# A change to a kernel

A Trainium2 kernel in raw Bass. Each change is traced through the code before it is run; then its result is given, and at the end why.

## The inputs

The reference program's inputs, by name, type and shape:

~~~text
x: float32 [8, 256, 256]
ctx_1024: float32 [8, 77, 256]
L0_attn_W_qkv: float32 [256, 768]
L0_attn_W_proj: float32 [256, 256]
L0_attn_b_proj: float32 [256]
L0_xattn_wq: float32 [256, 256]
L0_xattn_bq: float32 [256]
L0_xattn_wk: float32 [256, 256]
L0_xattn_bk: float32 [256]
L0_xattn_wv: float32 [256, 256]
L0_xattn_bv: float32 [256]
L0_xattn_wo: float32 [256, 256]
L0_xattn_bo: float32 [256]
L0_ffn_Wg: float32 [8, 256]
L0_ffn_W1: float32 [8, 682, 256]
L0_ffn_W2: float32 [8, 682, 256]
L0_ffn_W3: float32 [8, 256, 682]
L1_attn_ln_gamma: float32 [256]
L1_attn_ln_beta: float32 [256]
L1_attn_Wq: float32 [256, 1024]
L1_attn_Wk: float32 [256, 1024]
L1_attn_Wv: float32 [256, 1024]
L1_attn_Wo: float32 [1024, 256]
L1_xattn_Wv: float32 [16, 16]
L1_xattn_Wk: float32 [16, 16]
L1_xattn_Wq: float32 [16, 16]
L1_xattn_Wo: float32 [256, 256]
L1_xattn_bo: float32 [256]
L1_ffn_Wr: float32 [8, 256]
L1_ffn_W1: float32 [8, 1024, 256]
L1_ffn_b1: float32 [8, 1024]
L1_ffn_W2: float32 [8, 256, 1024]
L1_ffn_b2: float32 [8, 256]
~~~

## The kernel

This version passes the check below. Parts that the changes do not touch are left out, as marked.

~~~python
from contextlib import ExitStack
import concourse.bass as bass
from concourse import mybir
P = 128
ALU = mybir.AluOpType
ACT = mybir.ActivationFunctionType
AX = mybir.AxisListType
F32 = mybir.dt.float32
BF16 = mybir.dt.bfloat16
I32 = mybir.dt.int32
U32 = mybir.dt.uint32
B, S, D = 8, 256, 256
SC = 77
HEADS = 16
QT_N = S // P
DT = D // P
TILES = B * QT_N
# ... lines 18 to 20 left out
NB = 4
HALF_WINDOW = 64
MASKED = -1.0e30
EXPERTS = 8
TOP = 2
REGION = TILES
SPARES = QT_N * TOP + 1
TABLE_BLOCKS = EXPERTS * REGION + SPARES
TOKENS = B * S
TOKEN, GATE, FIRST_EXPERT, ROW = D, D + 1, D + 3, D + 4
def count(per_batch, b, j):
    return (b + 1) * per_batch + j + 1
def attention(nc, name, env, dh, windowed=False, cross=False, affine=None, q_scale=1.0,
# ... lines 34 to 36 left out
    X, ident, identb, neg_half, eps = env["X"], env["ident"], env["identb"], env["neg_half"], env["eps"]
    wmask = env.get("wmask")
# ... lines 39 to 41 left out
    G = 2 if cross else 1
# ... lines 43 to 46 left out
    first_key = (0, HALF_WINDOW) if windowed else (0, 0)
# ... lines 48 to 52 left out
    NT = NG // GP
    NF_OUT = NT + 1
    NV = 1 if cross else S // P
# ... lines 56 to 73 left out
    plan = {}
    start = 2
    if cross:
        plan = {1: [("f", ("ct", 0))], 2: [("f", ("xt", 0))], 3: [("f", qev[0]), ("k", kev[0])], 4: [("k", kev[1])],
                6: [("k", kev[2])]}
    else:
        plan[start] = [("f", ("xt", 0))]
# ... lines 81 to 87 left out
    with ExitStack() as stack:
        def sb(n, shape, dt=F32):
            return stack.enter_context(nc.sbuf_tensor(f"{name}_{n}", shape, dt))
        used = []
        def sem(n):
            used.append(nc.alloc_semaphore(f"{name}_{n}"))
            return used[-1]
        ps_s = stack.enter_context(nc.psum_tensor(f"{name}_ps_s", [P, 2, 512], F32))
        ps_t = stack.enter_context(nc.psum_tensor(f"{name}_ps_t", [P, 2, 512], F32))
        ps_o = stack.enter_context(nc.psum_tensor(f"{name}_ps_o", [P, 512], F32))
        RING = 1 if route else 2
        ps_f = stack.enter_context(nc.psum_tensor(f"{name}_ps_f", [P, RING, 512], F32))
        ps_r = stack.enter_context(nc.psum_tensor(f"{name}_ps_r", [P, 512], F32)) if route else None
        ps_k = stack.enter_context(nc.psum_tensor(f"{name}_ps_k", [P, 512], F32))
        stats = sb("stats", [P, QT_N, 6])
        mv = sb("mv", [P, QT_N, 2])
        veps = sb("veps", [P, QT_N])
        rstd = sb("rstd", [P, QT_N])
        carrier = sb("carrier", [P, 1])
        xn = sb("xn", [P, QT_N, D])
        xt = sb("xt", [P, DT, S])
# ... lines 109 to 111 left out
        k_m = [sb(f"k_m{i}", [P, HEADS, keys]) for i in range(2)]
        v_w = dv if dh == 16 else dh
        v_s = [sb(f"v_s{i}", [P, NV, HEADS, v_w]) for i in range(2)]
        pitch = S + HALF_WINDOW if windowed else width
        prob = sb("prob", [P, NB, QT_N * G, pitch])
# ... lines 117 to 121 left out
        o_t = sb("o_t", [P, NT, S])
        stats_done, var_done, rstd_done, xn_done = sem("stats"), sem("var"), sem("rstd"), sem("xn")
# ... lines 124 to 126 left out
        scores_done, max_done = sem("scores"), sem("max")
        exp_done, rtot_done, norm_done = sem("exp"), sem("rtot"), sem("norm")
        turned, turned_free = sem("turned"), [sem("turned_free0"), sem("turned_free1")]
# ... lines 130 to 133 left out
        bias_done, veps_done, carried = sem("bias"), sem("veps"), sem("carried")
# ... lines 135 to 139 left out
            index, index_f = sb("index", [P, QT_N, 8], U32), sb("index_f", [P, QT_N, TOP])
# ... lines 141 to 179 left out
        with nc.Block() as block:
# ... lines 181 to 530 left out
            def _(eng):
# ... lines 532 to 596 left out
                def tail(b, par):
                    if route:
# ... lines 599 to 603 left out
                        eng.wait_ge(scattered[1], (B // 2 + 1) * 64)
                run(step, front, tail, eng)
            @block.tensor
            def _(eng):
                for s, n in ((front_done, NF), (keys_done, NK), (scores_done, NU), (turned, NU), (out_done, NO)):
                    eng.sem_inc(s, n)
                if route:
                    eng.sem_inc(r_filled, 3)
# ... lines 612 to 627 left out
                def front_event(nb, par, ev):
# ... lines 629 to 632 left out
                    if ev[0] == "xt":
                        eng.wait_ge(xn_done, count(QT_N, nb, QT_N - 1))
# ... lines 635 to 643 left out
                    elif ev[0] == "q":
                        eng.wait_ge(front_free, count(NF, nb, f_at[("xt", 0)]))
                        for cc in range(per_bank):
                            ins = project(bank[:, cc * S:(cc + 1) * S], wq, (ev[1] * per_bank + cc) * P, P, xt)
                    else:
                        eng.wait_ge(front_free, count(NF, nb, f_at[("xt", 0)]))
# ... lines 650 to 658 left out
                def key_event(nb, par, ev):
# ... lines 660 to 663 left out
                    else:
                        eng.wait_ge(front_free, count(NF, nb, f_at[("xt", 0)]))
# ... lines 666 to 675 left out
                def scores(nb, par, j):
                    eng.wait_ge(exp_done, count(NU, nb, j - 2))
                    c = j * G // hpc
                    last_k = c if cross else c // per_bank
                    eng.wait_ge(keys_free, count(NK, nb, last_k))
                    eng.wait_ge(front_free, count(NF, nb, f_at[("q", c // per_bank)]))
                    for q in range(QT_N):
                        n = G * width
                        out = ps_s[:, j % 2, q * n:(q + 1) * n]
                        k0 = first_key[q]
                        h = head_of(j * G)
                        rhs = k_m[par][:, h:h + 3:2, :] if cross else k_m[par][:, h, k0:k0 + width]
                        ins = eng.matmul(out, q_t[par][:, c, q * P:(q + 1) * P], rhs, start=True, stop=not windowed)
                        if windowed:
                            ins = eng.matmul(out, identb[:, :], wmask[:, q, :], start=False, stop=True)
                    ins.then_inc(scores_done, 1)
                def turn(b, par, j):
# ... lines 693 to 705 left out
                    ins.then_inc(turned, 1)
                def values(b, par, g):
# ... lines 708 to 744 left out
                def step_values(kind, b, par, i):
                    if kind != "first" and i % UG == 0 and i >= UG:
                        values(b, par, i // UG - 1)
                    if kind in ("mid", "last") and i == 0:
                        values(b - 1, 1 - par, NG - 1)
                def route_step(b, par, i):
                    if not route or i not in (3, 4, 6):
                        return
                    e = (3, 4, 6).index(i)
                    eng.wait_ge(r_emptied, count(3, b, e - 1))
                    if e == 0:
                        eng.wait_ge(r_xn_done, count(1, b, 0))
                        for c in range(DT):
                            for q in range(QT_N):
                                ins = eng.transpose(ps_r[:, c * S + q * P:c * S + (q + 1) * P],
                                                    xr[:, par, q, c * P:(c + 1) * P], ident[:, :])
                    elif e == 1:
# ... lines 762 to 764 left out
                                                 route["wr"][:, t, :], start=(t == 0), stop=(t == DT - 1))
                    else:
                        eng.wait_ge(both_done, count(1, b, 0))
                        w = QT_N * EXPERTS
                        for a, m in enumerate((route["before"], route["ones"])):
                            ins = eng.matmul(ps_r[:, a * w:(a + 1) * w], m[:, :], both[:, :, :].rearrange("p q e -> p (q e)"),
                                             start=True, stop=True)
                    ins.then_inc(r_filled, 1)
                def tail(b, par):
                    values(b, par, NG - 1)
                    projection(b)
                    for i in range(NU):
                        route_step(b, par, i)
                def projection(b):
                    eng.wait_ge(out_free, count(NF_OUT, b, NT - 1))
                    for q in range(QT_N):
                        for g in range(NT):
                            ins = eng.matmul(ps_o[:, q * D:(q + 1) * D], o_t[:, g, q * P:(q + 1) * P], wo[:, g, :],
# ... lines 783 to 788 stand in the diff
    X, ident, neg_half, eps = env["X"], env["ident"], env["neg_half"], env["eps"]
    gamma, beta = affine
    DH = 64
    QUAD = 4
    STEPS = HEADS // QUAD
    RING = 2 * QUAD
    KT = S // P
    FIRST = ["x", "q0", "k0"]
    REST = ["k1", "q1", "v0", "v1", "v2", "v3", "q2"]
    PLAN = [[[(0, "k2")], [(-1, "o0")], [(-1, "o1")], []],
            [[(1, "x"), (0, "q3")], [(0, "k3")], [(1, "q0")], []],
            [[(1, "k0")], [(1, "k1")], [(1, "q1")], [(1, "v0")]],
            [[(1, "v1")], [(1, "v2")], [(1, "v3")], [(1, "q2")]]]
    steps = [(b, s) for b in range(B) for s in range(STEPS)]
    def plan(b, s, k):
        return [(b + n, e) for n, e in PLAN[s][k] if 0 <= b + n < B]
    events = [(0, e) for e in FIRST + REST] + [e for b, s in steps for k in range(QUAD) for e in plan(b, s, k) if e[1][0] != "o"]
    at = {ev: g for g, ev in enumerate(events)}
    on_scalar = [e[0] in "xq" for _, e in events]
    with ExitStack() as stack:
        def sb(n, shape, dt=F32):
            return stack.enter_context(nc.sbuf_tensor(f"{name}_{n}", shape, dt))
        used = []
        def sem(n):
            used.append(nc.alloc_semaphore(f"{name}_{n}"))
            return used[-1]
        ps_s = stack.enter_context(nc.psum_tensor(f"{name}_ps_s", [P, QUAD, 512], F32))
        ps_t = stack.enter_context(nc.psum_tensor(f"{name}_ps_t", [P, 512], F32))
        ps_o = stack.enter_context(nc.psum_tensor(f"{name}_ps_o", [P, 512], F32))
        ps_f = stack.enter_context(nc.psum_tensor(f"{name}_ps_f", [P, 2, 512], F32))
        stats, mv = sb("stats", [P, QT_N, 6]), sb("mv", [P, QT_N, 2])
        veps, rstd = sb("veps", [P, QT_N]), sb("rstd", [P, QT_N])
        xn, xt = sb("xn", [P, QT_N, D]), [sb(f"xt{i}", [P, DT, S]) for i in range(2)]
        q_t = [sb(f"q_t{i}", [P, HEADS // 2, S]) for i in range(2)]
        k_t = [sb(f"k_t{i}", [P, HEADS // 2, S]) for i in range(2)]
        v_s = [sb(f"v_s{i}", [P, KT, HEADS, DH]) for i in range(2)]
        prob = sb("prob", [P, RING, QT_N, S])
        nmax, total, rtot = (sb(n, [P, RING, QT_N]) for n in ("nmax", "total", "rtot"))
        prob_t = [sb(f"prob_t{i}", [P, QUAD, 512]) for i in range(2)]
        o_t = [sb(f"o_t{i}", [P, HEADS // 2, S]) for i in range(2)]
        stats_done, var_done, veps_done, rstd_done, xn_done = (sem(n) for n in ("stats", "var", "veps", "rstd", "xn"))
        made = sem("made")
        taken_scalar, taken_vector = sem("taken_scalar"), sem("taken_vector")
        scores_done, max_done, exp_done = sem("scores"), sem("max"), sem("exp")
        rtot_done, norm_done, turned = sem("rtot"), sem("norm"), sem("turned")
        even_out, odd_out = sem("even_out"), sem("odd_out")
        values_done, o_out = sem("values"), sem("o_out")
        projected, added = sem("projected"), sem("added")
# ... lines 837 to 847 left out
        with nc.Block() as block:
            @block.vector
            def _(eng):
                def norm(b, part):
                    tiles = range(b * QT_N, (b + 1) * QT_N)
                    if part == 0:
                        eng.wait_ge(x_back[b], 16)
                        for q, t in enumerate(tiles):
                            eng.bn_stats(stats[:, q, :], X[:, t, :]).then_inc(stats_done, 1)
                        eng.wait_ge(stats_done, (b + 1) * QT_N)
                        for q in range(QT_N):
                            ins = eng.bn_aggr(mv[:, q, :], stats[:, q, :])
                        ins.then_inc(var_done, 1)
                    else:
                        eng.wait_ge(rstd_done, b + 1)
                        if b:
                            eng.wait_ge(made, at[b - 1, "x"] + 1)
                        for q, t in enumerate(tiles):
                            ins = eng.tensor_scalar(xn[:, q, :], X[:, t, :], mv[:, q, 0:1], rstd[:, q:q + 1], ALU.subtract, ALU.mult)
                        ins.then_inc(xn_done, 1)
                def take(b, e):
                    if e[0] not in "kv":
                        return
                    g, n = at[b, e], int(e[1])
                    eng.wait_ge(made, g + 1)
                    if e[0] == "k":
                        dst = k_t[b % 2][:, 2 * n:2 * n + 2, :]
                        src = ps_f[:, g % 2, :].rearrange("p (c s) -> p c s", c=2)
                    else:
                        dst = v_s[b % 2][:, n // 2, n % 2 * 8:n % 2 * 8 + 8, :]
                        src = ps_f[:, g % 2, :].rearrange("p (h d) -> p h d", d=DH)
                    eng.tensor_copy(dst, src).then_inc(taken_vector, 1)
                def maximum(b, s, k):
                    j = head(b, s, k)
                    eng.wait_ge(scores_done, j + 1)
                    src = ps_s[:, k, :].rearrange("p (q s) -> p q s", q=QT_N)
                    eng.tensor_reduce(nmax[:, j % RING, :], src, AX.X, ALU.max, negate=True).then_inc(max_done, 1)
                def totals(b, s, pair):
                    j = head(b, s, 2 * pair)
                    eng.wait_ge(exp_done, j + 2)
                    eng.reciprocal(rtot[:, j % RING:j % RING + 2, :], total[:, j % RING:j % RING + 2, :]).then_inc(rtot_done, 1)
                def turned_out(b, s, k):
                    eng.wait_ge(turned, head(b, s, k) + 1)
                    eng.tensor_copy(prob_t[s % 2][:, k, :], ps_t[:, :]).then_inc(even_out, 1)
                def add_projection(b):
                    eng.wait_ge(projected, b + 1)
                    xb = X[:, b * QT_N:(b + 1) * QT_N, :]
                    eng.tensor_tensor(xb, xb, ps_o[:, :].rearrange("p (q d) -> p q d", q=QT_N), ALU.add).then_inc(added, 1)
# ... lines 896 to 929 left out
            def _(eng):
                def take(b, e):
                    if e[0] not in "xq":
                        return
                    g = at[b, e]
                    eng.wait_ge(made, g + 1)
                    src = ps_f[:, g % 2, :].rearrange("p (c s) -> p c s", c=2)
                    if e == "x":
                        for c in range(DT):
                            ins = eng.activation(xt[b % 2][:, c, :], src[:, c, :], ACT.Identity, bias=beta[:, c:c + 1], scale=gamma[:, c:c + 1])
                    else:
                        n = int(e[1])
                        ins = eng.activation(q_t[b % 2][:, 2 * n:2 * n + 2, :], src, ACT.Copy, scale=q_scale)
                    ins.then_inc(taken_scalar, 1)
                def exponentials(b, s, k):
                    j = head(b, s, k)
                    eng.wait_ge(max_done, j + 1)
# ... lines 947 to 949 left out
                    ins.then_inc(exp_done, 1)
                def out(b, s):
                    eng.wait_ge(values_done, nth(b, s))
                    eng.activation(o_t[b % 2][:, 2 * s:2 * s + 2, :], ps_o[:, :].rearrange("p (c s) -> p c s", c=2), ACT.Copy).then_inc(o_out, 1)
                def turned_out(b, s, k):
                    eng.wait_ge(turned, head(b, s, k) + 1)
                    eng.activation(prob_t[s % 2][:, k, :], ps_t[:, :], ACT.Copy).then_inc(odd_out, 1)
# ... lines 957 to 987 left out
                def spread(b):
                    eng.wait_ge(var_done, b + 1)
                    eng.tensor_tensor(veps[:, :], mv[:, :, 1], eps[:, 0:QT_N], ALU.add).then_inc(veps_done, 1)
                    eng.wait_ge(veps_done, b + 1)
                    eng.tensor_tensor(rstd[:, :], veps[:, :], neg_half[:, 0:QT_N], ALU.pow).then_inc(rstd_done, 1)
# ... lines 993 to 1039 left out
                def scores(b, s):
                    taken(eng, (b, f"q{s}"))
                    taken(eng, (b, f"k{s}"))
                    for pair in range(2):
                        j = head(b, s, 2 * pair)
                        if j >= QUAD:
                            eng.wait_ge(exp_done, j - QUAD + 2)
                        for q in range(QT_N):
                            for k in range(2):
                                rows = slice(k * DH, (k + 1) * DH)
                                ins = eng.matmul(ps_s[:, 2 * pair + k, q * S:(q + 1) * S], q_t[b % 2][rows, 2 * s + pair, q * P:(q + 1) * P],
                                                 k_t[b % 2][rows, 2 * s + pair, :], start=True, stop=True)
                                if q == QT_N - 1:
                                    ins.then_inc(scores_done, 1)
# ... lines 1054 to 1063 left out
                def values(b, s):
                    n = nth(b, s)
                    eng.wait_ge(even_out, 2 * n)
                    eng.wait_ge(odd_out, 2 * n)
                    if s == 0:
                        taken(eng, (b, "v3"))
                        if b:
                            eng.wait_ge(added, b)
                    if n > 1:
                        eng.wait_ge(o_out, n - 1)
                    for pair in range(2):
                        for c in range(KT):
                            for k in range(2):
                                ins = eng.matmul(ps_o[k * DH:(k + 1) * DH, pair * S:(pair + 1) * S], v_s[b % 2][:, c, 4 * s + 2 * pair + k, :],
                                                 prob_t[s % 2][:, 2 * pair + k, c * S:(c + 1) * S], start=(c == 0), stop=(c == KT - 1))
                    ins.then_inc(values_done, 1)
# ... lines 1080 to 1108 left out
LISTED = MAX_BLOCKS + 2
def expert_weights(nc, stack, name, columns, tiles, wa, wd, b1=None, b2=None):
    def sb(n, shape):
        return stack.enter_context(nc.sbuf_tensor(f"{name}_{n}", shape, F32))
# ... lines 1113 to 1129 left out
    def tb(n, shape, dt=F32):
# ... lines 1131 to 1153 left out
        linked(eng.tensor_tensor_scan(cum_f[:, 1:EXPERTS + 1], env["ones"][:, 0:EXPERTS], blocks_f[:, :], 0.0,
                                      ALU.mult, ALU.add))
        eng.tensor_copy(base_i[:, :], cum_f[:, :])
        linked(eng.tensor_scalar(blocks_f[:, :], blocks_f[:, :], -1.0, float(REGION), ALU.mult, ALU.add))
        shape = [P, LISTED, EXPERTS - 1]
# ... lines 1159 to 1172 left out
def moe(nc, name, env, gated, weights, listed, route=None, afterwards=None):
    ident = env["ident"]
    CHUNKS = 3 if gated else 4
    n_w = weights["loads"]
    used = list(listed["sems"])
    def sem(n):
        used.append(nc.alloc_semaphore(f"{name}_{n}"))
        return used[-1]
# ... lines 1181 to 1186 left out
    with ExitStack() as inner:
        def tb(n, shape, dt=F32):
            return inner.enter_context(nc.sbuf_tensor(f"{name}_{n}", shape, dt))
# ... lines 1190 to 1193 left out
        ps_y = inner.enter_context(nc.psum_tensor(f"{name}_ps_y", [P, 512], F32))
# ... lines 1195 to 1197 left out
        rows = tb("rows", [P, ROW])
# ... lines 1199 to 1202 left out
        turn, carried = tb("turn", [P, 1]), sem("carried")
# ... lines 1204 to 1211 left out
        cleared, through = sem("cleared"), sem("through")
        def experts_loop(eng, body, after=None):
# ... lines 1214 to 1229 left out
        with nc.Block() as block:
# ... lines 1231 to 1254 left out
            def _(eng):
                eng.dma_start(table[(TABLE_BLOCKS - 1) * P:TABLE_BLOCKS * P, :], route["zero"][:, 0, :]).then_inc(y_stored, 16)
                eng.wait_ge(route["kept"], 16 * B)
                eng.memset(turn[:, :], 0.0).then_inc(carried, 1)
                def carry(n):
                    eng.wait_ge(carried, n + 1)
                    eng.tensor_tensor(turn[:, :], env["eps"][:, 0:1], env["eps"][:, 0:1], ALU.add).then_inc(carried, 1)
                def body(n, par, pair, place, e):
                    eng.wait_ge(y_done, count(1, n, 0))
                    carry(n)
                    eng.indirect_dma_start(route["sums"], bass.IndirectOffsetOnAxis(ap=token[:, 0:1], axis=0), y[:, :], None,
                                           bounds_check=TOKENS - 1, oob_is_err=False, compute_op=ALU.add).then_inc(y_stored, 16)
                experts_loop(eng, body)
                last = eng.value_load(base_i[0:1, EXPERTS:EXPERTS + 1], min_val=EXPERTS, max_val=MAX_BLOCKS)
                eng.wait_ge(y_stored, (last + 1) * 16)
                carry(last)
# ... lines 1271 to 1342 left out
            def _(eng):
                if gated:
                    eng.sem_inc(hid_done, CHUNKS)
                    eng.memset(hid[:, CHUNKS - 1, P:2 * P], 0.0).then_inc(cleared, 1)
                    eng.wait_ge(cleared, 1)
                eng.sem_inc(y_done, 1)
                eng.sem_inc(about_taken, 1)
# ... lines 1350 to 1353 left out
                def take_about(n):
                    eng.wait_ge(rows_landed, (n + 1) * 16)
                    eng.tensor_copy(about[:, :], rows[:, D:ROW]).then_inc(about_taken, 1)
# ... lines 1357 to 1381 left out
                def body(n, par, pair, place, e):
# ... lines 1383 to 1393 left out
                    if not gated:
                        linked(eng.tensor_tensor(plain_y[:, :], made, b_down[par][:, :], ALU.add), n, 2)
                        made = plain_y[:, :]
                    eng.tensor_scalar(y[:, :], made, gate[:, 0:1], None, ALU.mult).then_inc(y_done, 1)
                experts_loop(eng, body)
    nc.clear_and_free_semaphores(used)
    nc.all_engine_barrier()
OUT_NAME = "out_0_dram"
def decoder(nc, a):
    with ExitStack() as stack:
        def sb(n, shape, dt=F32):
            return stack.enter_context(nc.sbuf_tensor(n, shape, dt))
        def sem(n):
            return nc.alloc_semaphore(n)
        X = sb("X", [P, TILES, D])
        ident, identb = sb("ident", [P, P]), sb("identb", [P, P], BF16)
        hmask16, hmask64 = sb("hmask16", [P, 8]), sb("hmask64", [P, 2])
        wmask = sb("wmask", [P, QT_N, S - HALF_WINDOW], BF16)
        neg_half, eps = sb("neg_half", [P, QT_N]), sb("eps", [P, QT_N])
        env = dict(X=X, ident=ident, identb=identb, hmask16=hmask16, hmask64=hmask64, wmask=wmask, neg_half=neg_half, eps=eps)
        before, ones = sb("before", [P, P]), sb("ones", [P, P])
        numbers, regions = sb("numbers", [P, LISTED]), sb("regions", [P, EXPERTS])
        env.update(ones=ones, numbers=numbers, regions=regions)
        zero = sb("zero", [P, 1, ROW])
        row_numbers, from_end = sb("row_numbers", [P, TABLE_BLOCKS]), sb("from_end", [P, TILES])
        env.update(row_numbers=row_numbers)
        taken = [sb(f"taken{i}", [P, EXPERTS]) for i in range(2)]
        wq0, wk0, wv0 = sb("wq0", [P, DT, D]), sb("wk0", [P, DT, D]), sb("wv0", [P, DT, D])
        wo0, bo0 = sb("wo0", [P, DT, D]), sb("bo0", [P, D])
# ... lines 1423 to 1431 left out
        consts, cleared, x_first, x_rest = sem("consts"), sem("cleared"), sem("x_first"), sem("x_rest")
        w0_landed, w1_landed, w3_landed = sem("w0_landed"), sem("w1_landed"), sem("w3_landed")
        wr_landed, ln_landed = sem("wr_landed"), sem("ln_landed")
        bias_scaled, zeroed = sem("bias_scaled"), sem("zeroed")
        kept, x_back = [sem(f"kept{i}") for i in range(2)], [sem(f"x_back{b}") for b in range(B)]
        table = nc.dram_tensor("expert_table", [ROWS, ROW], F32, kind="Internal").ap()
        sums0 = nc.dram_tensor("sums0", [TOKENS, D], F32, kind="Internal").ap()
# ... lines 1439 to 1441 left out
        with nc.Block() as block:
            @block.vector
            def _(eng):
                for m in (wq3, wk3, wv3):
                    eng.memset(m[:, :, :], 0.0).then_inc(cleared, 1)
                eng.memset(zero[:, :, :], 0.0).then_inc(cleared, 1)
            @block.gpsimd
            def _(eng):
# ... lines 1450 to 1454 left out
                for m in (ident, identb):
                    linked(eng.memset(m[:, :], 0.0))
                    linked(eng.affine_select(out=m[:, :], in_=m[:, :], compare_op=ALU.not_equal, fill=1.0, base=0,
                                             pattern=[[-1, P]], channel_multiplier=1))
                for m, w in ((hmask16, 16), (hmask64, 64)):
                    linked(eng.memset(m[:, :], 1.0))
                    linked(eng.affine_select(out=m[:, :], in_=m[:, :], compare_op=ALU.is_ge, fill=0.0, base=0,
                                             pattern=[[-w, P // w]], channel_multiplier=1))
                    linked(eng.affine_select(out=m[:, :], in_=m[:, :], compare_op=ALU.is_ge, fill=0.0, base=w - 1,
                                             pattern=[[w, P // w]], channel_multiplier=-1))
                linked(eng.memset(wmask[:, :, :], 0.0))
                for q in range(QT_N):
                    apart = q * (P - HALF_WINDOW)
                    m = wmask[:, q, :]
                    for sign in (1, -1):
                        linked(eng.affine_select(out=m, in_=m, compare_op=ALU.is_ge, fill=MASKED,
                                                 base=HALF_WINDOW - sign * apart, pattern=[[sign, S - HALF_WINDOW]],
                                                 channel_multiplier=-sign))
# ... lines 1473 to 1475 left out
                linked(eng.affine_select(out=before[:, :], in_=ones[:, :], compare_op=ALU.is_gt, fill=0.0,
                                         base=0, pattern=[[1, P]], channel_multiplier=-1))
                linked(eng.iota(numbers[:, :], pattern=[[1, LISTED]], base=0, channel_multiplier=0,
                                allow_small_or_imprecise_dtypes=True))
                linked(eng.iota(row_numbers[:, :], pattern=[[P, TABLE_BLOCKS]], base=0, channel_multiplier=1,
                                allow_small_or_imprecise_dtypes=True))
                linked(eng.iota(from_end[:, :], pattern=[[-P, TILES]], base=TOKENS, channel_multiplier=-1,
                                allow_small_or_imprecise_dtypes=True))
                for m in (regions, *taken):
                    linked(eng.iota(m[:, :], pattern=[[REGION * P, EXPERTS]], base=0, channel_multiplier=0,
                                    allow_small_or_imprecise_dtypes=True))
            @block.scalar
            def _(eng):
                for dst, w in ((wq0, "wq0"), (wk0, "wk0"), (wv0, "wv0"), (wo0, "wo0")):
                    eng.dma_start(dst[:, :, :], tiled(a[w])).then_inc(w0_landed, 16)
                eng.dma_start(bo0[:, :], a["bo0"].unsqueeze(0).to_broadcast([P, D])).then_inc(w0_landed, 16)
            @block.sync
            def _(eng):
                eng.dma_start(X[:, 0:QT_N, :], x_v[:, 0:QT_N, :]).then_inc(x_first, 16)
                eng.dma_start(X[:, QT_N:TILES, :], x_v[:, QT_N:TILES, :]).then_inc(x_rest, 16)
        def later_loads(eng):
            def column(dst, v, s):
                eng.dma_start(dst[:, :], v.rearrange("(t p) -> p t", p=P), allow_slow_non_contiguous=True).then_inc(s, 16)
            def row(dst, v, s):
                eng.dma_start(dst[:, :], v.unsqueeze(0).to_broadcast([P, D])).then_inc(s, 16)
# ... lines 1501 to 1505 left out
            row(bo1, a["bo1"], w1_landed)
            for dst, w in ((wq2, "wq2"), (wk2, "wk2"), (wv2, "wv2"), (wo2, "wo2")):
                eng.dma_start(dst[:, :, :], tiled(a[w])).then_inc(w2_landed, 16)
            eng.wait_ge(cleared, 4)
            eng.dma_start(table[0:ROWS - SPARES * P, :].rearrange("(k p) d -> p k d", p=P), zero[:, :, :].to_broadcast([P, ROWS // P - SPARES, ROW])
                          ).then_inc(zeroed, 16)
            for dst, w in ((wr0, "wr0"), (wr1, "wr1")):
                eng.dma_start(dst[:, :, :], tiled(a[w])).then_inc(wr_landed, 16)
            column(gamma, a["gamma"], ln_landed)
            column(beta, a["beta"], ln_landed)
            for dst, w in ((wq3, "wq3"), (wk3, "wk3"), (wv3, "wv3")):
                for h in range(HEADS):
                    r = h % 8 * 16
                    eng.dma_start(dst[r:r + 16, h // 8, h * 16:(h + 1) * 16], a[w]).then_inc(w3_landed, 16)
            eng.dma_start(wo3[:, :, :], tiled(a["wo3"])).then_inc(w3_landed, 16)
            row(bo3, a["bo3"], w3_landed)
        W0, W1, W3 = 5 * 16, 8 * 16, (3 * HEADS + 2) * 16
# ... lines 1523 to 1530 stand in the diff
                eng.wait_ge(w1_landed, W1)
                eng.activation(bq1s[:, :], bq1[:, :], ACT.Copy, scale=16 ** -0.5).then_inc(bias_scaled, 1)
                eng.wait_ge(bias_scaled, 1)
        def load_tokens(eng):
            summed = sums0.rearrange("(t p) d -> p t d", p=P)
            for b in range(B):
                tiles = slice(b * QT_N, (b + 1) * QT_N)
                eng.dma_start(X[:, tiles, :], summed[:, tiles, :]).then_inc(x_back[b], 16)
        def first_experts(weights):
            def loads(eng):
                for e in range(2):
                    weights["load"](eng, e, e)
            return loads
        with ExitStack() as inner:
            weights = expert_weights(nc, inner, "L0f", GATED_COLUMNS, GATED_TILES, a["w12_0"], a["w3_0"])
            listed = block_list(nc, inner, "L0r", env, routes[0])
            attention(nc, "L0x", env, dh=16, cross=True, q_scale=16 ** -0.5, wq=wq1, wk=wk1, wv=wv1, wo=wo1, bq=bq1s,
                      bk=bk1, bv=bv1, bo=bo1, ctx_dram=a["ctx"], w_landed=((w1_landed, W1), (wr_landed, 32)),
                      route=routes[0], other_loads=first_experts(weights))
            moe(nc, "L0f", env, True, weights, listed, route=routes[0], afterwards=load_tokens)
        attention_quads(nc, "L1a", env, wq2, wk2, wv2, wo2, (gamma, beta), 1 / 8, ((w2_landed, 64), (ln_landed, 32)), x_back)
        with ExitStack() as inner:
            weights = expert_weights(nc, inner, "L1f", PLAIN_TILES * P, PLAIN_TILES, a["w1_1"], a["w2_1"], a["b1_1"], a["b2_1"])
            listed = block_list(nc, inner, "L1r", env, routes[1])
            attention(nc, "L1x", env, dh=16, cross=True, q_scale=D ** -0.5, wq=wq3, wk=wk3, wv=wv3, wo=wo3, bo=bo3,
                      ctx_dram=a["ctx"], w_landed=((w3_landed, W3),), route=routes[1],
                      other_loads=first_experts(weights))
            moe(nc, "L1f", env, False, weights, listed, route=routes[1])
def kernel(**inputs):
# ... lines 1560 to 1566 left out
    for at, tail_at, w in ((0, TAIL_AT, i["L0_ffn_W1"]), (full, 0, i["L0_ffn_W2"])):
        up0[:, :, at:at + full] = w[:, 0:full].transpose(0, 2, 1)
# ... lines 1569 to 1595 left out
~~~

## The check

Each version is built for the chip and then run in the instruction-level simulator with its race detector on. The run must end, and the outputs must be finite and agree with the reference within bounds. A version can fail by a data race, a semaphore race, a deadlock, NaN or inf, wrong values, a read of memory that it has not written, or a refusal by the build. The simulator fills memory that was never written with NaN and refuses most reads of bytes that still belong to an earlier tile.

## Change 1, to the kernel above

~~~diff
--- before.py
+++ after.py
@@ -783,6 +783,349 @@
                                              start=(g == 0), stop=(g == NT - 1))
                     ins.then_inc(out_done, 1)
                 run(step, front, tail, eng)
+        nc.clear_and_free_semaphores(used)
+        nc.all_engine_barrier()
+def attention_banded(nc, name, env, q_scale, wq, wk, wv, wo, bo, x_landed, w_landed, other_loads):
+    X, ident, neg_half, eps = env["X"], env["ident"], env["neg_half"], env["eps"]
+    DH, GROUPS, UNITS = 16, 4, 4
+    W = S - HALF_WINDOW
+    KT = S // P
+    first_key = (0, HALF_WINDOW)
+    BANKS = 7
+    PLAN = [[(1, "k")], [(1, "q")], [(-1, "o")], [(1, "v"), (2, "x")]]
+    FIRST, REST = ["x", "k", "q"], [(0, "v"), (1, "x")]
+    units = B * UNITS
+    def plan(u):
+        return [(u // UNITS + n, e) for n, e in PLAN[u % UNITS] if 0 <= u // UNITS + n < B]
+    def part(u):
+        return u // UNITS, u % UNITS // 2, u % 2
+    turns = [("e", 0, e) for e in FIRST] + [("s", 0, r) for r in range(GROUPS)] + [("e", *e) for e in REST]
+    for u in range(units):
+        if u + 1 < units:
+            turns += [("s", u + 1, r) for r in range(GROUPS)]
+        turns += [("m", u, 0)] + [("e", *e) for e in plan(u)] + [("p", u, r) for r in range(GROUPS)]
+    turns.append(("e", B - 1, "o"))
+    at = {t: i for i, t in enumerate(turns)}
+    by_scalar = [t[1:] for t in turns if t[0] == "e" and t[2] in "xqv"]
+    by_vector = [t[1:] for t in turns if t[0] == "e" and t[2] == "k"]
+    with ExitStack() as stack:
+        def sb(n, shape, dt=F32):
+            return stack.enter_context(nc.sbuf_tensor(f"{name}_{n}", shape, dt))
+        used = []
+        def sem(n):
+            used.append(nc.alloc_semaphore(f"{name}_{n}"))
+            return used[-1]
+        ring = [stack.enter_context(nc.psum_tensor(f"{name}_ps{i}", [P, 512], F32)) for i in range(BANKS)]
+        ps_o = stack.enter_context(nc.psum_tensor(f"{name}_ps_o", [P, 512], F32))
+        mask, minus, ones = sb("mask", [P, 2]), sb("minus", [P, 2]), sb("ones", [P, 2, 2 * DH])
+        scale, none = sb("scale", [P, 2]), sb("none", [P, 1])
+        band = sb("band", [P, QT_N, W])
+        stats, mv = sb("stats", [P, QT_N, 6]), sb("mv", [P, QT_N, 2])
+        veps, rstd = sb("veps", [P, QT_N]), sb("rstd", [P, QT_N])
+        xn, xt = sb("xn", [P, QT_N, D]), sb("xt", [P, DT, S])
+        q_m = [[sb(f"q_m{i}{v}", [P, 2, S]) for v in range(2)] for i in range(2)]
+        k_m = [[sb(f"k_m{i}{v}", [P, 2, S]) for v in range(2)] for i in range(2)]
+        v_s = [sb(f"v_s{i}", [P, KT, HEADS, 2 * DH]) for i in range(2)]
+        masked = sb("masked", [P, W])
+        tops = [sb(f"tops{i}", [P, QT_N, P]) for i in range(UNITS)]
+        prob = [sb(f"prob{i}", [P, GROUPS, KT, W]) for i in range(2)]
+        rsum, o_t = sb("rsum", [P, S]), sb("o_t", [P, 2, S])
+        built, cleared = sem("built"), sem("cleared")
+        stats_done, var_done, veps_done, rstd_done, xn_done = (sem(n) for n in ("stats", "var", "veps", "rstd", "xn"))
+        made, out_scalar, out_vector = sem("made"), sem("out_scalar"), sem("out_vector")
+        scores_done, masked_done, max_done = sem("scores"), sem("masked"), sem("max")
+        tops_turned, shifted = sem("tops_turned"), sem("shifted")
+        turned, exp_done, banded = sem("turned"), sem("exp"), sem("banded")
+        values_done, rsum_done, o_out = sem("values"), sem("rsum"), sem("o_out")
+        projected, added, biased = sem("projected"), sem("added"), sem("biased")
+        events = [t[1:] for t in turns if t[0] == "e" and t[2] != "o"]
+        def bank(*turn):
+            return ring[at[turn] % BANKS]
+        def wait_out(eng, b, e):
+            if e == "o":
+                eng.wait_ge(added, b + 1)
+            elif e == "k":
+                eng.wait_ge(out_vector, by_vector.index((b, e)) + 1)
+            else:
+                eng.wait_ge(out_scalar, by_scalar.index((b, e)) + 1)
+        def wait_free(eng, *turn):
+            if at[turn] < BANKS:
+                return
+            kind, u, r = turns[at[turn] - BANKS]
+            if kind == "e":
+                wait_out(eng, u, r)
+            elif kind == "s":
+                eng.wait_ge(max_done, u * GROUPS + r + 1)
+            elif kind == "m":
+                eng.wait_ge(shifted, u + 1)
+            else:
+                eng.wait_ge(exp_done, u * GROUPS + r + 1)
+        def odd_even(v):
+            return v.rearrange("p (a two) (half d) -> p a (two half) d", two=2, half=2)[:, :, 0::3, :]
+        with nc.Block() as block:
+            @block.sync
+            def _(eng):
+                other_loads(eng)
+            @block.vector
+            def _(eng):
+                for i in range(2):
+                    eng.memset(v_s[i][:, :, :, :], 0.0).then_inc(cleared, 1)
+                for i in range(UNITS):
+                    eng.memset(tops[i][:, :, :], 0.0).then_inc(cleared, 1)
+                for v in range(2):
+                    other = slice(DH * (1 - v), DH * (1 - v) + 1)
+                    eng.tensor_reduce(mask[:, v:v + 1], env["hmask16"][:, v::2], AX.X, ALU.add).then_inc(built, 1)
+                    eng.tensor_reduce(minus[:, v:v + 1], ident[:, DH * (1 - v)::2 * DH], AX.X, ALU.add, negate=True).then_inc(built, 1)
+                    eng.memset(ones[:, v, :], 0.0).then_inc(built, 1)
+                    eng.wait_ge(built, 4 * v + 3)
+                    eng.memset(ones[:, v, v * DH:(v + 1) * DH], 1.0).then_inc(built, 1)
+                eng.memset(none[:, :], 0.0).then_inc(built, 1)
+                eng.wait_ge(built, 9)
+                eng.tensor_scalar(scale[:, :], mask[:, :], float(q_scale), None, ALU.mult).then_inc(built, 1)
+                eng.tensor_copy(band[:, :, :], env["wmask"][:, :, :]).then_inc(built, 1)
+                def norm(b, half):
+                    tiles = range(b * QT_N, (b + 1) * QT_N)
+                    if half == 0:
+                        for q, t in enumerate(tiles):
+                            eng.bn_stats(stats[:, q, :], X[:, t, :]).then_inc(stats_done, 1)
+                        eng.wait_ge(stats_done, (b + 1) * QT_N)
+                        for q in range(QT_N):
+                            ins = eng.bn_aggr(mv[:, q, :], stats[:, q, :])
+                        ins.then_inc(var_done, 1)
+                    else:
+                        eng.wait_ge(rstd_done, b + 1)
+                        if b:
+                            eng.wait_ge(made, events.index((b - 1, "x")) + 1)
+                        for q, t in enumerate(tiles):
+                            ins = eng.tensor_scalar(xn[:, q, :], X[:, t, :], mv[:, q, 0:1], rstd[:, q:q + 1], ALU.subtract, ALU.mult)
+                        ins.then_inc(xn_done, 1)
+                def take(b, e):
+                    if e == "k":
+                        eng.wait_ge(made, events.index((b, e)) + 1)
+                        for v in range(2):
+                            ins = eng.tensor_scalar(k_m[b % 2][v][:, :, :], bank("e", b, e)[:, :].rearrange("p (c s) -> p c s", c=2),
+                                                    mask[:, v:v + 1], minus[:, v:v + 1], ALU.mult, ALU.add)
+                        ins.then_inc(out_vector, 1)
+                    elif e == "o":
+                        eng.wait_ge(projected, b + 1)
+                        eng.wait_ge(biased, b + 1)
+                        xb = X[:, b * QT_N:(b + 1) * QT_N, :]
+                        eng.tensor_tensor(xb, xb, bank("e", b, e)[:, :].rearrange("p (q d) -> p q d", q=QT_N), ALU.add).then_inc(added, 1)
+                def maximum(u, r):
+                    b, c, v = part(u)
+                    n = u * GROUPS + r
+                    eng.wait_ge(scores_done, n + 1)
+                    at_row = 2 * DH * r + DH * (1 - v)
+                    for q in range(QT_N):
+                        k = n * QT_N + q
+                        if k:
+                            eng.wait_ge(masked_done, k)
+                        ins = eng.tensor_tensor_reduce(masked[:, :], bank("s", u, r)[:, q * W:(q + 1) * W], band[:, q, :], 1.0, -3.0e38,
+                                                       ALU.add, ALU.max, tops[u % UNITS][:, q, at_row:at_row + 1]).then_inc(masked_done, 1)
+                    eng.wait_ge(masked_done, (n + 1) * QT_N)
+                    eng.sem_inc(max_done, 1)
+                def shift(u):
+                    b, c, v = part(u)
+                    eng.wait_ge(tops_turned, u + 1)
+                    q = q_m[b % 2][v][:, c, :]
+                    eng.tensor_tensor(q, q, bank("m", u, 0)[:, 0:S], ALU.add).then_inc(shifted, 1)
+                def sums(b, c):
+                    eng.wait_ge(values_done, 2 * (b * 2 + c + 1))
+                    eng.reciprocal(rsum[:, :], ps_o[:, S:2 * S]).then_inc(rsum_done, 1)
+                def out(b, c):
+                    eng.wait_ge(rsum_done, b * 2 + c + 1)
+                    if c == 0 and b:
+                        eng.wait_ge(projected, b)
+                    eng.tensor_tensor(o_t[:, c, :], ps_o[:, 0:S], rsum[:, :], ALU.mult).then_inc(o_out, 1)
+                for s, v in x_landed[:1]:
+                    eng.wait_ge(s, v)
+                norm(0, 0)
+                norm(0, 1)
+                for s, v in x_landed[1:]:
+                    eng.wait_ge(s, v)
+                norm(1, 0)
+                eng.wait_ge(built, 11)
+                eng.wait_ge(cleared, 2 + UNITS)
+                for e in FIRST:
+                    take(0, e)
+                norm(1, 1)
+                for r in range(GROUPS):
+                    maximum(0, r)
+                for u in range(units):
+                    b, c, v = part(u)
+                    whole = part(u - 2)[:2] if v == 1 and u > 1 else None
+                    if whole:
+                        sums(*whole)
+                    shift(u)
+                    for r in range(GROUPS):
+                        if u + 1 < units:
+                            maximum(u + 1, r)
+                        if whole and r == 1:
+                            out(*whole)
+                    for e in plan(u):
+                        take(*e)
+                    if b + 2 < B and u % UNITS == 1:
+                        norm(b + 2, 0)
+                    if b + 2 < B and u % UNITS == 2:
+                        norm(b + 2, 1)
+                sums(B - 1, 1)
+                out(B - 1, 1)
+                take(B - 1, "o")
+            @block.scalar
+            def _(eng):
+                eng.wait_ge(built, 11)
+                def take(b, e):
+                    if e not in "xqv":
+                        return
+                    eng.wait_ge(made, events.index((b, e)) + 1)
+                    src = bank("e", b, e)[:, :].rearrange("p (c s) -> p c s", c=2)
+                    if e == "x":
+                        ins = eng.activation(xt[:, :, :], src, ACT.Copy)
+                    elif e == "q":
+                        for v in range(2):
+                            ins = eng.activation(q_m[b % 2][v][:, :, :], src, ACT.Identity, bias=none[:, 0:1], scale=scale[:, v:v + 1])
+                    else:
+                        eng.wait_ge(cleared, 2)
+                        for t in range(KT):
+                            ins = eng.activation(odd_even(v_s[b % 2][:, t, :, :]), src[:, t, :].rearrange("p (a two d) -> p a two d", two=2, d=DH),
+                                                 ACT.Copy)
+                    ins.then_inc(out_scalar, 1)
+                def exponential(u, r):
+                    eng.wait_ge(turned, u * GROUPS + r + 1)
+                    if u >= 2:
+                        eng.wait_ge(values_done, u - 1)
+                    eng.activation(prob[u % 2][:, r, :, :], bank("p", u, r)[:, 0:KT * W].rearrange("p (t w) -> p t w", t=KT),
+                                   ACT.Exp).then_inc(exp_done, 1)
+                for e in FIRST:
+                    take(0, e)
+                for e in REST:
+                    take(*e)
+                for u in range(units):
+                    for e in plan(u):
+                        take(*e)
+                    for r in range(GROUPS):
+                        exponential(u, r)
+            @block.gpsimd
+            def _(eng):
+                def spread(b):
+                    eng.wait_ge(var_done, b + 1)
+                    eng.tensor_tensor(veps[:, :], mv[:, :, 1], eps[:, 0:QT_N], ALU.add).then_inc(veps_done, 1)
+                    eng.wait_ge(veps_done, b + 1)
+                    eng.tensor_tensor(rstd[:, :], veps[:, :], neg_half[:, 0:QT_N], ALU.pow).then_inc(rstd_done, 1)
+                def window(u, r):
+                    eng.wait_ge(exp_done, u * GROUPS + r + 2)
+                    for t in range(KT):
+                        for sign, cols in ((1, slice(0, HALF_WINDOW * (1 + t))), (-1, slice(HALF_WINDOW * (1 + t), W))):
+                            n = cols.stop - cols.start
+                            p = prob[u % 2][:, r:r + 2, t, cols]
+                            base = HALF_WINDOW * (1 - t) + cols.start if sign == 1 else HALF_WINDOW * (1 + t) - cols.start
+                            ins = eng.affine_select(out=p, in_=p, compare_op=ALU.is_ge, fill=0.0, base=base,
+                                                    pattern=[[0, 2], [sign, n]], channel_multiplier=-sign)
+                    ins.then_inc(banded, 1)
+                def bias(b):
+                    xb = X[:, b * QT_N:(b + 1) * QT_N, :]
+                    eng.wait_ge(xn_done, b + 1)
+                    eng.tensor_tensor(xb, xb, bo[:, :].unsqueeze(1).to_broadcast([P, QT_N, D]), ALU.add).then_inc(biased, 1)
+                for b in range(2):
+                    spread(b)
+                for s, v in w_landed:
+                    eng.wait_ge(s, v)
+                for u in range(units):
+                    if u % UNITS == 0:
+                        bias(u // UNITS)
+                    for r in range(0, GROUPS, 2):
+                        window(u, r)
+                    if u % UNITS == 1 and u // UNITS + 2 < B:
+                        spread(u // UNITS + 2)
+            @block.tensor
+            def _(eng):
+                for s, v in w_landed:
+                    eng.wait_ge(s, v)
+                eng.wait_ge(cleared, 2 + UNITS)
+                eng.wait_ge(built, 11)
+                def make(b, e):
+                    out = bank("e", b, e)
+                    wait_free(eng, "e", b, e)
+                    if e == "x":
+                        eng.wait_ge(xn_done, b + 1)
+                        for c in range(DT):
+                            for q in range(QT_N):
+                                ins = eng.transpose(out[:, c * S + q * P:c * S + (q + 1) * P], xn[:, q, c * P:(c + 1) * P], ident[:, :])
+                    elif e == "o":
+                        eng.wait_ge(o_out, 2 * (b + 1))
+                        for q in range(QT_N):
+                            for c in range(2):
+                                ins = eng.matmul(out[:, q * D:(q + 1) * D], o_t[:, c, q * P:(q + 1) * P], wo[:, c, :], start=(c == 0), stop=(c == 1))
+                    else:
+                        wait_out(eng, b, "x")
+                        for c in range(2):
+                            for t in range(DT):
+                                lhs, rhs = (xt[:, t, c * P:(c + 1) * P], wv[:, t, :]) if e == "v" else (
+                                    (wq if e == "q" else wk)[:, t, c * P:(c + 1) * P], xt[:, t, :])
+                                ins = eng.matmul(out[:, c * S:(c + 1) * S], lhs, rhs, start=(t == 0), stop=(t == DT - 1))
+                    ins.then_inc(projected if e == "o" else made, 1)
+                def rows(r):
+                    return slice(2 * DH * r, 2 * DH * (r + 1))
+                def scores(u):
+                    b, c, v = part(u)
+                    wait_out(eng, b, "q")
+                    wait_out(eng, b, "k")
+                    for r in range(GROUPS):
+                        wait_free(eng, "s", u, r)
+                    for q in range(QT_N):
+                        for r in range(GROUPS):
+                            ins = eng.matmul(bank("s", u, r)[:, q * W:(q + 1) * W], q_m[b % 2][v][rows(r), c, q * P:(q + 1) * P],
+                                             k_m[b % 2][v][rows(r), c, first_key[q]:first_key[q] + W], start=True, stop=True)
+                            if q == QT_N - 1:
+                                ins.then_inc(scores_done, 1)
+                def turn_tops(u):
+                    wait_free(eng, "m", u, 0)
+                    eng.wait_ge(max_done, (u + 1) * GROUPS)
+                    for q in range(QT_N):
+                        ins = eng.transpose(bank("m", u, 0)[:, q * P:(q + 1) * P], tops[u % UNITS][:, q, :], ident[:, :])
+                    ins.then_inc(tops_turned, 1)
+                def turned_scores(u):
+                    b, c, v = part(u)
+                    eng.wait_ge(shifted, u + 1)
+                    for r in range(GROUPS):
+                        wait_free(eng, "p", u, r)
+                    for t in range(KT):
+                        for r in range(GROUPS):
+                            ins = eng.matmul(bank("p", u, r)[:, t * W:(t + 1) * W], k_m[b % 2][v][rows(r), c, t * P:(t + 1) * P],
+                                             q_m[b % 2][v][rows(r), c, first_key[t]:first_key[t] + W], start=True, stop=True)
+                            if t == KT - 1:
+                                ins.then_inc(turned, 1)
+                def values(u):
+                    b, c, v = part(u)
+                    eng.wait_ge(banded, (u + 1) * GROUPS // 2)
+                    if v == 0:
+                        wait_out(eng, b, "v")
+                        if u:
+                            eng.wait_ge(o_out, u // 2)
+                    for summed in range(2):
+                        for t in range(KT):
+                            for r in range(GROUPS):
+                                o = summed * S + first_key[t]
+                                lhs = ones[:, v, :] if summed else v_s[b % 2][:, t, c * 8 + 2 * r + v, :]
+                                ins = eng.matmul(ps_o[rows(r), o:o + W], lhs, prob[u % 2][:, r, t, :], start=(v == 0 and not summed and t == 0),
+                                                 stop=(v == 1 and t == KT - 1), skip_group_check=True)
+                    ins.then_inc(values_done, 1)
+                for e in FIRST:
+                    make(0, e)
+                scores(0)
+                for e in REST:
+                    make(*e)
+                for u in range(units):
+                    if u + 1 < units:
+                        scores(u + 1)
+                    turn_tops(u)
+                    for e in plan(u):
+                        make(*e)
+                    turned_scores(u)
+                    if u:
+                        values(u - 1)
+                values(units - 1)
+                make(B - 1, "o")
         nc.clear_and_free_semaphores(used)
         nc.all_engine_barrier()
 def attention_quads(nc, name, env, wq, wk, wv, wo, affine, q_scale, w_landed, x_back):
@@ -1523,8 +1866,8 @@
         routes = [dict(wr=wr, taken=t, experts=numbers[:, 0:EXPERTS], before=before, ones=ones, from_end=from_end,
                        table=table, zero=zero, zeroed=((zeroed, 16),), sums=sums, kept=k)
                   for wr, t, sums, k in ((wr0, taken[0], sums0, kept[0]), (wr1, taken[1], a["out"].rearrange("b s d -> (b s) d"), kept[1]))]
-        attention(nc, "L0a", env, dh=16, windowed=True, q_scale=16 ** -0.5, wq=wq0, wk=wk0, wv=wv0, wo=wo0, bo=bo0,
-                  x_landed=((x_first, 16), (x_rest, 16)), w_landed=((w0_landed, W0),), other_loads=later_loads)
+        attention_banded(nc, "L0a", env, 16 ** -0.5, wq0, wk0, wv0, wo0, bo0, ((x_first, 16), (x_rest, 16)),
+                         ((w0_landed, W0),), later_loads)
         with nc.Block() as block:
             @block.scalar
             def _(eng):
~~~

### Trace

1. Hunks.
   - Hunk 1 adds `attention_banded`. It has seven one-bank ring tensors plus `ps_o`, and SBUF tiles `mask`, `minus`, `ones`, `scale`, `none`, `band`, `q_m`, `k_m`, `v_s`, `masked`, `tops`, `prob`, `rsum`, `o_t` and others. It adds 25 semaphores and streams for five engines.
   - Hunk 2 replaces the windowed `attention` call with it, using the same weights, landing semaphores and loader.

2. Space. `ring` and `ps_o` are 8 banks of 2 KiB, exactly PSUM. Per partition, `prob` takes 2·4·2·192·4 = 12288·2 = 24576 bytes, `q_m` and `k_m` 8 KiB each, `v_s` 8 KiB and `tops` 4 KiB. The full total cannot be formed, but the replaced routine held `k_m` with 16 heads × keys, so growth is not evident.

3. Algebra of the mask rows. `mask[:, v]` sums `hmask16[:, v::2]`, giving 1 on heads of parity v. `minus` is -1 where p = 16(1-v) mod 32. So `k_m` holds -1 in row 32r+16(1-v), where `q_m` is first 0 (scale 0, bias 0). `at_row = 2 * DH * r + DH * (1 - v)` is that same row. The transpose puts the maximum of query q·128+p in that row, and `shift` adds it to `q_m`. The second product is therefore score minus maximum. `tops[u % UNITS]` always has the same v, so its other columns stay zero.

4. Setup counts. `built` runs 1, 2, 3 for v=0; the wait 4v+3 = 3 passes; then 4; then 5, 6, 7, wait 7, 8; `none` makes 9; `scale` 10, `band` 11. `cleared` reaches 2+4 = 6. All waits match, and each read of a vector-made constant on the vector engine has a wait.

5. Do ring turns match issue order? Turns 0-2 are x0, k0, q0; 3-6 are s0; 7 is v0, 8 x1; 9-12 s1; 13 m0; 14 k1; 15-18 p0. TensorE issues exactly that. Turn 7 waits for x0 taken, turns 10-12 for maxima of unit 0, turn 13 for s(0,3), turns 16-18 for s(1,0..2). Vector runs `shift(0)` and then `maximum(1, r)`, which needs only scores already issued.

6. Middle unit, u=7 (plan v2, x3). p(7,0..3) are seven turns after s(8,0..3). Vector reaches those maxima after `shift(7)`, but first calls `sums(1,0)`, waiting `values_done` 6. `values(5)` is issued in TensorE iteration 6, so it arrives. At r=1, `out(1,0)` waits `projected` 1; projection of batch 0 is in iteration 6, waiting `o_out` 2, and `out(0,1)` ran in vector iteration 5. No cycle appears.

7. An "o" bank: turn o(0) in u=6 is reused by s(8,2), which waits `added` 1. Vector adds at the end of iteration 6, after `projected` and `biased`. `bias(0)` ran on GpSimd at u=0. Closed.

8. Last trips. At u=31 there is no next score; vector does `sums(7,0)` and `out(7,0)`. TensorE issues `values(30)` and `values(31)`; vector waits `values_done` 32 and then produces `o_out` 16; `make(7,"o")` waits 16. This finishes.

9. Event counters. `by_scalar` is x0, q0, v0, x1, q1, v1, x2 and ScalarE takes them so: `FIRST`, `REST`, then plans. `events` omits "o", as `made` does. The counts agree.

10. Buffer reuse. `k_m`, `q_m` and `v_s` of batch b+1 overwrite those of b-1. Their makes follow the last use by unit 4b-1 on TensorE: `values(4b-1)` is in iteration 4b, and v(b+1) is made in iteration 4b+3. The Trainium skill states that matmuls complete in program order, so `made` covers the readers. `xt` is rewritten by x(b+2), made after v(b+1). `prob[u % 2]` is guarded by `eng.wait_ge(values_done, u - 1)`. `tops` reuse follows `tops_turned`, waited on in the earlier `shift`.

11. Norm path. `xn` waits on the previous x transpose. `spread(b+2)` runs after GpSimd's unit 4b+1 windows, and vector needs `rstd_done` at the end of 4b+2. Those windows need only unit 4b+1 exponentials, whose score banks depend on maxima of 4b+2 already issued. `rstd` overwriting follows `var_done` of a later vector instruction, after the reader in its FIFO.

12. Does `values` accumulate correctly? At v=0, t=0, each r starts with `start=True` on quadrant r, columns 0-191. That clears the bank's bits for that quadrant, as the Trainium skill states for `first_mm`. t=1 writes 64-255, adding on 64-191 and overwriting 192-255. The sum columns 256-511 behave alike. v=1 adds everywhere, with zero halves in `v_s` and `ones`. The next pair starts only after `o_out` u//2.

13. Collisions between row tiles? Scores use row tiles 32r, and each r has its own ring bank; `values` uses column tiles in different quadrants with full K. Start partition 96 is among the positions that the Trainium skill lists.

14. Band. With diff = query − key = col − 64t − p, the first select tests 64+diff ≥ 0 on columns below 64(1+t), and the second 64−diff ≥ 0 on the rest. A lower violation needs col < 63+64t and an upper one col > 64(1+t)+p, so coverage is complete. `window` waits r+2 exponentials and `banded` reaches 2(u+1).
    Could an out-of-band exponential overflow? It is taken relative to the in-band maximum and reaches inf only for a gap above about 88. The data are not printed; normalised inputs scaled by 1/4 make that unlikely.

15. Operands. `odd_even` merges strides 32 and 16 into 4 steps of 16 and takes 0 and 3: even heads low, odd heads high, as `values` reads. `tensor_tensor_reduce` has one PSUM input and one SBUF input. GpSimd touches only SBUF. `masked` rewrites wait on `masked_done`, and `max_done` is raised only after that wait. The call's exact signature is not visible.

16. Weighing. No fault was established. The riskiest access is the unflagged write of sum columns in `ps_o`, closed by `start=(v == 0 and not summed and t == 0)` per quadrant after the `o_out` wait. Lesser risks are builder acceptance of the reduce and 32-row tiles, and overflow outside the band. The forecast is a pass.

Verdict before the run: it passes the check (chance of passing: 76 in 100).

### Result

The version passed the check. It also gave the right result on a Trainium2 chip.

## Why change 1 passed

A near version failed with a data race:

~~~text
RaceCondition: Single-core race (core 0)
READ(bo0) without proper synchronization with prior op WRITE(bo0) that updates w0_landed to 80, but this READ only waited on w0_landed >= 0. The prior op is SDMA packets on HWDGE queue of Activation (qActDynamicHW) engines 0,1,2,3,4,5,6,7,8,9,10,11,12,13,14,15 (#4 on engine 0).
Prior Instruction I-126 : ACT DMACopy out=[dt.float32@bo0_set:[[256, 128], [1, 256]]] in=[dt.float32@in_bo0_dram_set:[[0, 128], [1, 256]]] queue=qActDynamicHW mode=Copy oob_is_err=True cce_op=AluOpType.bypass single_packet=False ant_dge_precooked=True  update:S[w0_landed]+=16
[cut]
~~~

From that version to this one:

~~~diff
--- before.py
+++ after.py
@@ -1029,4 +1029,6 @@
                 for b in range(2):
                     spread(b)
+                for s, v in w_landed:
+                    eng.wait_ge(s, v)
                 for u in range(units):
                     if u % UNITS == 0:
~~~

It could most easily have broken where GpSimd's `bias(b)` reads `bo`. `bo0` is filled by a DMA issued from the `nc.scalar` queue. That DMA is the fifth load adding 16 to `w0_landed`, so `W0` = 5·16 = 80.

`bias(0)` itself waits only on `xn_done` reaching 1, which orders X and says nothing of the weights. The loop `for s, v in w_landed: eng.wait_ge(s, v)`, placed after `spread` and before `bias(0)`, makes GpSimd wait for 80. The tensor stream has the same loop, but the first `biased` increment needs nothing from that stream.

The near version lacks exactly those two GpSimd lines. Its message names the write, I-126 into `bo0`, says it takes `w0_landed` to 80, and says the read waited on `w0_landed >= 0`. The message is cut before it names the reader; it is `bias`, the only read of `bo` in `attention_banded`, which is printed whole.

The deciding rule comes from the message and the Trainium skill's DMA page: the data has landed only once the full semaphore increment has arrived. The version also gave the right result on the chip; whether the near version would harm a chip run is not run. How the old `attention` ordered its read of `bo0` is in left-out lines.

The trace in hindsight. No single step decided it: ring order (5 to 8), reuse (10) and `ps_o` accumulation (12) carried the pass. The wait before `bias` was never examined; step 15 says only "GpSimd touches only SBUF", and step 16 names `ps_o` as riskiest.

Step 1, "25 semaphores", is false: the printed `sem` calls make 24. Step 2, "2·4·2·192·4 = 12288·2 = 24576 bytes", is false: one `prob` tile is 4·2·192·4 = 6144 bytes and two make 12288.

Step 2's space total and step 15's call signature rested on left-out or unseen code, and step 14's overflow bound on a guess about the data. The pass settles builder acceptance of space, the reduce and the 32-row tiles, and shows no harmful overflow on the test's inputs.

To carry over. When a rewrite moves a bias add, check that its engine's own stream, or a chain it waits on, covers the semaphore of the DMA that loads the bias. A wait in the matmul stream covers only what depends on that stream.
